# A change to a kernel

A Trainium2 kernel in raw Bass. Each change is traced through the code before it is run; then its result is given, and at the end why.

## The inputs

The reference program's inputs, by name, type and shape:

~~~text
x: float32 [32, 128, 144]
cond_1152: float32 [32, 144]
L0_cond_W_qkv: float32 [144, 432]
L0_cond_b_qkv: float32 [432]
L0_cond_W_proj: float32 [144, 144]
L0_cond_b_proj: float32 [144]
L0_cond_W_fc1: float32 [144, 576]
L0_cond_b_fc1: float32 [576]
L0_cond_W_fc2: float32 [576, 144]
L0_cond_b_fc2: float32 [144]
L0_cond_W_ada: float32 [144, 864]
L0_cond_b_ada: float32 [864]
L1_cond_w_adaln: float32 [144, 864]
L1_cond_b_adaln: float32 [864]
L1_cond_w_qkv: float32 [144, 432]
L1_cond_b_qkv: float32 [432]
L1_cond_w_proj: float32 [144, 144]
L1_cond_b_proj: float32 [144]
L1_cond_w_gate: float32 [144, 4]
L1_cond_w1: float32 [4, 144, 576]
L1_cond_b1: float32 [4, 576]
L1_cond_w2: float32 [4, 576, 144]
L1_cond_b2: float32 [4, 144]
L2_cond_ln1_w: float32 [144]
L2_cond_ln1_b: float32 [144]
L2_cond_wq: float32 [144, 144]
L2_cond_wk: float32 [144, 144]
L2_cond_wv: float32 [144, 144]
L2_cond_wo: float32 [144, 144]
L2_cond_wo_b: float32 [144]
L2_cond_ln2_w: float32 [144]
L2_cond_ln2_b: float32 [144]
L2_cond_fc1_w: float32 [144, 576]
L2_cond_fc1_b: float32 [576]
L2_cond_fc2_w: float32 [576, 144]
L2_cond_fc2_b: float32 [144]
L2_cond_ada_w: float32 [144, 864]
L2_cond_ada_b: float32 [864]
L3_cond_P: float32 [144, 64]
L3_cond_W: float32 [2016, 144]
L3_cond_b: float32 [2016]
~~~

## The kernel

This version passes the check below. Parts that the changes do not touch are left out, as marked.

~~~python
import numpy as np
import concourse.bass as bass
from concourse import mybir
from contextlib import ExitStack
F32 = mybir.dt.float32
F32R = mybir.dt.float32r
ALU = mybir.AluOpType
ACT = mybir.ActivationFunctionType
AX = mybir.AxisListType
NB, T, C = 32, 128, 144
NH, HD = 16, 9
LAYERS = 3
C0 = 128
C1 = C - C0 + 1
S3 = 3 * C1
XW = C0 + S3
G, HG, HP = 4, 4, 32
WQKV = 2 * G * 128 + C
WC = 3 * C
FF = 4 * C
NE = 4
EXPERTS = (1, NE, 1)
FTILES = ((5,), (5, 4, 5, 4), (5,))
FTOT = tuple(sum(f) for f in FTILES)
WM = (FF, NE * FF + NE, FF)
WMX = max(WM)
FT = 5
RSQRT_BITS = 0x5f3759df
HM_SLOT = ((13, 14, 15, 16, 17, 0, 1, 2, 3, 4), (13, 14, 15, 16, 17, 10, 11, 12, 0, 1, 2, 3, 4, 5, 6, 7, 8, 9))
MT = 4
NM = NB // MT
NP = NB // 2
NL = NP + MT // 2
RD = 64
# ... lines 35 to 38 left out
K_ID, K_MQ, K_MK, K_MH, K_MW, K_IOTA, K_EYE, K_SGN, K_LOW = 0, 128, 129, 130, 131, 132, 133, 197, 261
K_N = K_LOW + NE * NE
FWD, BWD = 15, 6
RADD = bass.bass_isa.ReduceOp.add
def wait(eng, sem, value):
    if isinstance(value, int) and value <= 0:
        return
    eng.wait_ge(sem, value)
def cut(start, size):
    return slice(start, start + size) if isinstance(start, int) else bass.ds(start, size)
def program(nc, d, out, gates_dram, skew_dram):
    ctx = ExitStack()
    with ctx:
        def sb(name, shape, dt=F32):
            return ctx.enter_context(nc.sbuf_tensor(name, shape, dt))
        def sem(name):
            return ctx.enter_context(nc.semaphore(name))
        X = sb("X", [128, NB * C])
        K = sb("K", [128, K_N])
        ident = K[:, K_ID:K_ID + 128]
# ... lines 59 to 66 left out
        col1 = sb("col1", [S3, LAYERS, 4, NB])
        lnc = sb("lnc", [128, 8])
        Ahi, Alo = sb("Ahi", [C0, WC], F32R), sb("Alo", [C0, WC], F32R)
        AW3 = sb("AW3", [128, WC], F32R)
        Mhi, Mlo = sb("Mhi", [C0, WMX], F32R), sb("Mlo", [C0, WMX], F32R)
        MW3 = sb("MW3", [128, WMX], F32R)
        wp0, wp1 = sb("wp0", [C0, 2, C]), sb("wp1", [128, 2, C])
# ... lines 74 to 91 stand in the diff
        BIG = sb("BIG", [128, 10240 + 2 * WMX])
        VAf = sb("VA", [128, 4 * NH * HP + 32])
        VA = VAf[:, 0:4 * NH * HP].rearrange("p (b h w) -> p b h w", b=4, h=NH)
        def V_heads(slot):
            half = 8 * HP + HD + 1
            return VAf[:, slot * NH * HP:slot * NH * HP + 2 * half].rearrange("p (j n) -> p j n", j=2)[:, :, 0:8 * HP]\
                .rearrange("p j (h w) -> p j h w", w=HP)[:, :, :, 0:HD]
# ... lines 99 to 101 left out
        oT = BIG[:, 5410:5922].rearrange("p (b n) -> p b n", b=2)
# ... lines 103 to 119 left out
        crow = A4[:, 0:LAYERS * XW].rearrange("p (l c) -> p l c", l=LAYERS)
# ... lines 121 to 124 left out
        qprod, qtau, qdiag = sb("qprod", [128, 2, C]), sb("qtau", [128, RD]), sb("qdiag", [128, RD])
        qs, qc = sb("qscalars", [128, 8]), sb("qexponents", [128, 2])
        qtree = [sb(f"qtree{n}", [128, 2, n]) for n in (72, 36, 18, 9, 4, 2, 1)]
        v_rows = skew_dram.rearrange("a b -> (a b)")[0:RD * C].rearrange("(k c) -> k c", c=C)
        QP = qprod[:, :, 0:2 * RD]
        QU, qupd = sb("QU", [128, 2, RD]), sb("qupdate", [128, C])
        SKH = RD * RD // 2
        SW0 = (BIG[:, 2560:2560 + SKH], BIG[:, RAW0 + 2 * WQKV:RAW0 + 2 * WQKV + SKH])
        SW1 = [w2f[:, FT * C + n * 512:FT * C + (n + 1) * 512] for n in range(4)]
        SW1 += [BIG[0:C1, 4608:5120], crow[0:C1, :, :].rearrange("p l c -> p (l c)")[:, 0:512],
                gate[0:C1, :, :].rearrange("p b c -> p (b c)")[:, 0:512], b2[0:C1, :, :].rearrange("p e c -> p (e c)")[:, 0:512]]
# ... lines 136 to 143 left out
        PS = [PSA[:, 0:512], PSA[:, 512:1024], PSB[:, 0:512], PSB[:, 512:1024]]
# ... lines 145 to 154 left out
            sem("columns_turned"), sem("columns_ready"))
        s_cln = sem("columns_steps")
        s_st0, s_var, s_ln = sem("first_stats"), sem("variance_ready"), sem("rstd_steps")
# ... lines 158 to 165 stand in the diff
        pv_done, ot_ev = sem("pv_done"), sem("ot_copied")
        otr_done, rs_done, norm_done = sem("o_back"), sem("rsum_done"), sem("o_normalised")
        ot2_done, oT_ev = sem("o_transposed"), sem("oT_copied")
# ... lines 169 to 176 left out
        g_tp, g_row = sem("router_product"), sem("router_rows_ready")
        m_gate = [sem("mlp_gate_loaded0"), sem("mlp_gate_loaded1")]
        q_ld, q_step, qr_done = sem("p_loaded"), sem("qr_step"), sem("u_ready")
        q_ps, q_at, q_row = sem("p_transposed"), sem("p_rows_ready"), [sem("column_broadcast0"), sem("column_broadcast1")]
# ... lines 181 to 187 left out
        def load_rows(eng, dst, rows, s):
            eng.dma_start(dst[0:C1 - 1, :], rows[C0:C, :]).then_inc(s, 16)
            eng.dma_start(dst[C1 - 1:C1, :], rows[C:C + 1, :]).then_inc(s, 16)
# ... lines 191 to 199 left out
        def n_h(l, mlp):
            return l * (NP + NM + 1) + mlp * (NP + 1)
# ... lines 202 to 209 left out
        def qkv_bank(pn, s):
            return PS[3 if pn % NP == 0 and s else 4]
        def turn_bank(pn, j):
            return PS[5 if j == 3 else 4]
        def tail_bank(b):
            return PS[3 if b == NB - 2 else 7]
        def compact(t, rows):
            qk = t[0:rows, 0:2 * G * 128].rearrange("p (h w) -> p h w", w=HP)[:, :, 0:HD]
# ... lines 218 to 223 stand in the diff
            sp.dma_start(ctmp[:, 0, :], d["cond_t"][0:C0, :]).then_inc(ld_cond, 16)
            sp.dma_start(ctmp[0:C - C0, 1, :], d["cond_t"][C0:C, :]).then_inc(ld_cond, 16)
            sp.dma_start(K[:, :], d["consts"]).then_inc(ld_cond, 16)
# ... lines 227 to 237 left out
            def load_wp(l):
                for n in range(NH):
                    h, at = 8 * (n % 2) + 4 * (n // 4 % 2) + 2 * (n // 8) + n // 2 % 2, HD * n
                    rows = max(0, min(HD, C0 - at))
                    if rows:
                        sp.dma_start(wp0[at:at + rows, l % 2, :], d[f"wp{l}"][HD * h:HD * h + rows, :]).then_inc(ld_wp, 16)
                    if rows < HD:
                        at = max(at, C0) - C0
                        sp.dma_start(wp1[at:at + HD - rows, l % 2, :], d[f"wp{l}"][HD * h + rows:HD * h + HD, :]).then_inc(ld_wp, 16)
                sp.dma_start(wp1[C - C0:C1, l % 2, :], d[f"wp{l}"][C:C + 1, :]).then_inc(ld_wp, 16)
# ... lines 248 to 252 left out
            sp.dma_start(lnc[0:S3, 4:8], d["ln_col"][C0:XW, :]).then_inc(ld_ln, 16)
# ... lines 254 to 257 left out
            for l in range(LAYERS):
# ... lines 259 to 288 left out
                if l == 1:
                    for s in range(2):
                        sp.dma_start(P0[s * RD:(s + 1) * RD, :].rearrange("i (n j) -> i n j", n=NHALF),
                                     skew_dram[s * NHALF:(s + 1) * NHALF, :].rearrange("n (i j) -> i n j", i=RD)).then_inc(sk_ld, 16)
# ... lines 293 to 313 left out
        def _(dve):
            V = nc.vector
            V.memset(sc1[:, :], 1.0).then_inc(s_silu, 1)
# ... lines 317 to 322 stand in the diff
            dve.wait_ge(s_silu, 2)
            V.reciprocal(ctmp[:, 2, :], ctmp[:, 2, :])
# ... lines 325 to 328 left out
            for q in range(4):
                last = V.memset(onec[q * NB:(q + 1) * NB, :], float(q % 2))
# ... lines 331 to 337 stand in the diff
                dve.wait_ge(va_set, 2)
                for j in range(2):
                    at = j * (HD + 1) + HD
                    V.memset(VA[:, :, 8 * j:8 * j + 8, at:at + 1], 1.0)
            def first_stats(q):
                dve.wait_ge(ld_x[q], 16)
                for b in range(8 * q, 8 * q + 8):
                    V.bn_stats(st6[:, b:b + 1, :], xb(b)).then_inc(s_st0, 1)
            def columns(l, ps):
                dve.wait_ge(s_ct, 1 if l == 0 else LAYERS)
                V.tensor_copy(col0[:, l, :, :], ps[:, 0:128].rearrange("p (k n) -> p k n", k=4))
                V.tensor_copy(col1[:, l, :, :], ps[0:S3, 128:256].rearrange("p (k n) -> p k n", k=4)).then_inc(s_cev, 1)
# ... lines 350 to 367 left out
            def qkv_split(l):
# ... lines 369 to 371 left out
                hi, lo, w3 = (t[:, 0:2 * C].rearrange("p (h w) -> p h w", w=HD) for t in (Ahi, Alo, AW3))
# ... lines 373 to 416 left out
            def deviations(l, mlp, part):
                for k in range(13):
                    deviation(l, mlp, part, k)
# ... lines 420 to 433 stand in the diff
                dve.wait_ge(y_read, ny + 1)
                V.tensor_tensor(xb(b), xb(b), ytmp[:, b % 2, :], ALU.add).then_inc(x_new, 1)
                dve.wait_ge(x_new, n + 1)
                dve.wait_ge(s_const, 1)
                V.bn_stats(st6[:, cut(b, 1), :], xb(b)).then_inc(res_done, 1)
# ... lines 439 to 452 stand in the diff
                                    PSA[:, :].rearrange("p (r g k) -> p r g k", r=2, g=G),
                                    AX.X, ALU.max, negate=True).then_inc(max_done, 1)
                def max_row(b, u):
                    dve.wait_ge(mt_done, NB * l + b + 1)
                    q = Q[:, u // 2, :, (u % 2) * 128:(u % 2) * 128 + 128]
                    V.tensor_tensor(q, q.bitcast(F32), PS[5][:, 0:128].rearrange("p (o n) -> p o n", o=1).broadcast_to([128, G, 128]),
# ... lines 459 to 462 left out
                def inverse_sums(b, u):
                    dve.wait_ge(otr_done, NB * l + b + 1)
                    V.reciprocal(rsum[:, u % 2, :].rearrange("p (s j) -> p s j", j=2), back_heads(b)[:, :, :, HD]).then_inc(rs_done, 1)
# ... lines 466 to 473 left out
                def pair(i, dev=None, stats=None, late=None):
                    def at(lag):
                        return 0 <= i - lag < NB // 2
                    def step(k):
# ... lines 478 to 544 left out
                def passage(rows, low, ones):
# ... lines 546 to 566 left out
            def mlp(l, nxt):
                if nxt:
                    next_pair, next_low, next_second, next_passage = nxt
                def mlp_rows(m, par, part=range(MT)):
                    for s in part:
                        normalise(MT * m + s, MT * par + s)
# ... lines 573 to 579 stand in the diff
                        rt[:, 0:16], rt[:, 16:80], rt[:, 80:144], rt[:, 144:160], rt[:, 160:176], rt[:, 176:192],
                        rt[:, 192:208], rt[:, 208:224], rt[:, 224:228], rt[:, 228:232], rt[:, 232:236], rt[:, 236:240],
                        rt[:, 240:256])
                    def q4(a):
                        return a.rearrange("p (s e j) -> p s e j", s=MT, e=NE)
                    lj = lg.rearrange("p (s o j) -> p s o j", s=MT, o=1).broadcast_to([128, MT, NE, NE])
                    le = lg.rearrange("p (s e o) -> p s e o", s=MT, o=1).broadcast_to([128, MT, NE, NE])
                    low = K[:, K_LOW:K_N].rearrange("p (o e j) -> p o e j", o=1, e=NE).broadcast_to([128, MT, NE, NE])
                    if not first:
                        dve.wait_ge(g_th, m + 1)
                        dve.wait_ge(g_steps, n0 + 10)
# ... lines 591 to 593 left out
                        dve.wait_ge(g_steps, n0 + 11)
                        V.tensor_tensor(cw, t0, t1, ALU.add).then_inc(g_steps, 1)
                        dve.wait_ge(g_steps, n0 + 12)
# ... lines 597 to 599 left out
                    dve.wait_ge(g_steps, n0 + 1)
                    V.tensor_tensor(q4(gt), lj, le, ALU.is_gt)
                    V.tensor_tensor(q4(eq), lj, le, ALU.is_equal).then_inc(g_steps, 1)
                    dve.wait_ge(g_steps, n0 + 2)
                    V.tensor_tensor(q4(eq), q4(eq), low, ALU.mult).then_inc(g_steps, 1)
                    dve.wait_ge(g_steps, n0 + 3)
                    V.tensor_tensor(gt, gt, eq, ALU.add).then_inc(g_steps, 1)
                    dve.wait_ge(g_steps, n0 + 4)
                    V.tensor_reduce(rk, gt.rearrange("p (a j) -> p a j", j=NE), AX.X, ALU.add).then_inc(g_steps, 1)
                    dve.wait_ge(g_steps, n0 + 5)
                    V.tensor_scalar(r0, rk, 0.0, 0.5, ALU.is_equal, ALU.mult)
                    V.tensor_scalar(r1, rk, 1.0, 0.5, ALU.is_equal, ALU.mult).then_inc(g_steps, 1)
                    dve.wait_ge(g_steps, n0 + 6)
# ... lines 613 to 673 left out
                def expert_sums(m, e, batches, gate_par=None, gr=None):
# ... lines 675 to 677 left out
                    for s in batches:
                        n = (n_unit(l) + EXPERTS[l] * m + e) * MT + s
                        ps = PS[6 + s % 2][:, 0:C]
# ... lines 681 to 701 left out
                def mlp_out(m, par, gr, part=range(MT)):
                    last_n = (n_unit(l) + EXPERTS[l] * (m + 1)) * MT
                    n0 = n_batch(l, 1) + MT * m
# ... lines 705 to 825 left out
            attentions = [attention(l) for l in range(LAYERS)]
            for l in range(LAYERS):
                pair, passage = attentions[l][0], attentions[l][3]
                rows, low, step, mlp_out = mlp(l, attentions[l + 1] if l + 1 < LAYERS else None)
# ... lines 830 to 860 left out
        def _(act):
            S = nc.scalar
# ... lines 863 to 870 left out
            def column_rows(l, ps):
                act.wait_ge(s_cps, l + 1)
                S.activation(crow[:, l, :], ps[:, 0:XW], ACT.Identity, bias=onec[:, 0:1]).then_inc(s_crow, 1)
            column_rows(0, PS[0])
            act.wait_ge(q_ps, 1)
            S.activation(QA[:, :], PS[6][:, 0:C], ACT.Copy).then_inc(q_at, 1)
# ... lines 877 to 881 left out
            def mlp_cast(l, q):
# ... lines 883 to 887 left out
                S.activation(Mhi[:, at], wr[:, at], ACT.Copy).then_inc(m_cast, 1)
                S.activation(MW3[0:S3, at], wr3[:, at], ACT.Copy).then_inc(m_cast, 1)
            def qkv_cast(l):
                wr, wr3 = raw(WQKV)
                act.wait_ge(ld_wq, 112 * (l + 1))
                wait(act, qkv_ps, NB * l)
                for t, (qk, v) in ((Ahi, compact(wr, C0)), (AW3[0:S3, :], compact(wr3, S3))):
                    S.activation(t[:, 0:2 * C].rearrange("p (h w) -> p h w", w=HD), qk, ACT.Copy)
                    S.activation(t[:, 2 * C:WC], v, ACT.Copy).then_inc(a_cast, 1)
            def setup_rest():
# ... lines 898 to 901 left out
                S.activation(gate_rows, PS[6][:, 0:GT], ACT.Copy).then_inc(s_gev, 1)
            def skew_copies():
                act.wait_ge(sk_ps, 2)
                for h in range(2):
                    S.activation(SV[:, h * 512:(h + 1) * 512], PS[2 + h][:, :], ACT.Copy).then_inc(sk_ev, 1)
# ... lines 907 to 919 stand in the diff
                    act.wait_ge(hf_ready, n_h(l, 0) + P + 1)
                    if P >= 2:
# ... lines 922 to 930 stand in the diff
                    wait(act, qk_turn, 4 * pn - 2 + 2 * s if pn else 0)
                    if n < 2:
# ... lines 933 to 946 stand in the diff
                    wait(act, s2_done, 4 * (pn - 2) + 2 * s + 2)
                    S.activation((Q, KK)[j % 2][:, pn % 2, :, s * 128:(s + 1) * 128],
                                 turn_bank(pn, j)[:, :].rearrange("p (g n) -> p g n", g=G), ACT.Copy).then_inc(qk_rd, 1)
                def exps(b, u, a):
                    act.wait_ge(s2_done, 2 * (NB * l + b) + 2 - a)
                    if b == 0:
                        wait(act, f2_done, n_unit(l) * MT)
                    if l == 1 and b == 0:
                        act.wait_ge(sk_st, 64)
                    wait(act, pv_done, NB * l + b - 1)
                    S.activation(PT[:, u % 2, a, :], PSB[:, :], ACT.Exp, scale=float(HD) ** -0.5).then_inc(exp_done, 1)
                def out_copy(b, u):
                    n = NB * l + b
                    act.wait_ge(pv_done, n + 1)
                    wait(act, otr_done, n - 1)
                    S.activation(OTs[:, u % 2, :], PS[6][:, 0:256], ACT.Copy).then_inc(ot_ev, 1)
                def oT_copy(b, u):
# ... lines 964 to 971 stand in the diff
                    e, o, pn = 2 * i, 2 * i + 1, NP * l + i
# ... lines 973 to 980 stand in the diff
                        oT_copy(e - 4, e % 2)
                    if last:
                        exps(o - 2, o % 2, 1)
                    if at(0):
                        qk_copy(pn, 2)
                    if at(1):
                        out_copy(e - 2, e % 2)
                    if at(0):
# ... lines 989 to 995 stand in the diff
                        oT_copy(o - 4, o % 2)
                    if at(-1):
                        qk_copy(pn + 1, 0)
# ... lines 999 to 1010 left out
                def passage(gelus, modulate, cast):
# ... lines 1012 to 1019 left out
                    gelus(0, 0, 0, range(1, 2))
                    modulate(1, range(2))
                    out_copy(b + 3, 1)
                    oT_copy(b + 2, 0)
                    gelus(0, 0, 0, range(2, 4))
# ... lines 1025 to 1038 stand in the diff
                gelu = ACT.Gelu if l == 2 else ACT.Gelu_apprx_tanh
                def mlp_modulate(m, part=range(MT)):
# ... lines 1041 to 1059 stand in the diff
                def gelus(m, par, e, part=None):
                    j0 = sum(FTILES[l][:e])
                    for j in range(j0, j0 + FTILES[l][e]) if part is None else part:
                        n = n_f1(l) + FTOT[l] * m + j
                        act.wait_ge(f1_done, n + 1)
                        if m:
                            wait(act, f2_done, (n_unit(l) + (4 * (m - 1) + 2 + e // 2 * 2 if l == 1 else m - 1)) * MT)
# ... lines 1067 to 1069 left out
                        slot = HM_SLOT[l % 2][j if l == 1 else 5 * par + j]
                        S.activation(hm[0:rows, slot, :], PS[(par * FTOT[l] + j) % 2][0:rows, :], gelu).then_inc(gelu_done, 1)
                def mlp_step(m, par):
# ... lines 1073 to 1076 left out
                    act.wait_ge(g_tp, m + 1)
                    S.activation(logits, PS[2][0:NE, :], ACT.Copy).then_inc(g_row, 1)
# ... lines 1079 to 1081 left out
                    S.activation(rt[:, 236:240], rt[:, 232:236], ACT.Tanh).then_inc(g_th, 1)
# ... lines 1083 to 1139 left out
            attentions = [attention(l) for l in range(LAYERS)]
            qkv_cast(0)
            for l in range(LAYERS):
                pair = attentions[l][0]
                gelus, modulate, cast, step = mlp(l, attentions[l + 1] if l + 1 < LAYERS else None)
                if l == 0:
                    pair(-2)
                    pair(-1)
                for i in range(NP):
# ... lines 1149 to 1155 stand in the diff
        def _(pe):
            mm = nc.tensor.matmul
            def column_products(l, ps):
                for src, s, first in ((AC0, sc0, True), (AC1, sc1, False)):
                    for kind in range(4):
                        last = mm(ps[kind * NB:(kind + 1) * NB, 0:XW], s[:, :], src[l][:, kind * XW:(kind + 1) * XW],
                                  start=first, stop=not first)
                last.then_inc(s_cps, 1)
            def columns_turn(l, ps):
                pe.wait_ge(s_crow, l + 1)
                nc.tensor.transpose(ps[:, 0:128], crow[:, l, 0:C0], ident)
                nc.tensor.transpose(ps[0:S3, 128:256], crow[:, l, C0:XW], ident).then_inc(s_ct, 1)
# ... lines 1168 to 1185 left out
            column_products(0, PS[0])
            pe.wait_ge(q_ld, 64)
# ... lines 1188 to 1196 stand in the diff
                        a, b = b, a
                    last = mm(o, a, b, start=(k == 0), stop=(k == 3))
                return last
            def attention(l):
                def turn(P, par):
                    pe.wait_ge(xh_ready, n_batch(l, 0) + 2 * P + (4 if P == NL - 1 else 2))
                    if P < 2:
                        wait(pe, hf_ready, n_h(l, 0) + P)
                    else:
                        pe.wait_ge(mrow, NB * l + 2 * P - 3)
# ... lines 1207 to 1213 stand in the diff
                    pe.wait_ge(h_ready, n_h(l, 0) + P + 1)
                    if P:
                        pe.wait_ge(qk_rd, 4 * pn - 1 + 3 * s)
                    else:
                        wait(pe, qk_rd, 4 * pn)
# ... lines 1219 to 1237 stand in the diff
                        wait(pe, max_done, 2 * (NB * l + b1) + a)
                    if b2 is not None:
                        pe.wait_ge(mrow, NB * l + b2 + 1)
                        wait(pe, exp_done, 2 * (NB * l + b2) + a)
                    for g in range(G):
                        for r in range(2):
                            if b1 is not None:
                                rows, q0, par = slice(HP * (2 * a + r), HP * (2 * a + r + 1)), (b1 % 2) * 128, b1 // 2 % 2
                                one = mm(PS[r][:, g * 128:(g + 1) * 128], Q[rows, par, g, q0:q0 + 128],
                                         KK[rows, par, g, q0:q0 + 128], start=True, stop=True)
                                if g == G - 1 and r == 1:
                                    one.then_inc(s1_done, 1)
# ... lines 1250 to 1256 left out
                def pv(b, u, a):
# ... lines 1258 to 1260 left out
                    if a == 1:
                        wait(pe, ot_ev, n)
                        pe.wait_ge(v_ev, n + 1)
# ... lines 1264 to 1296 left out
                def pair(i):
                    def at(lag):
                        return 0 <= i - lag < NB // 2
# ... lines 1300 to 1349 left out
                def passage(first, turn_rows):
# ... lines 1351 to 1360 left out
                    pe.wait_ge(h_ready, n_h(l, 0) + NL)
# ... lines 1362 to 1379 left out
            def mlp(l, nxt):
                if nxt:
                    next_pair, next_turn, next_product, next_qk, next_passage = nxt
                def turn_rows(m, par):
                    pe.wait_ge(xh_ready, n_batch(l, 1) + MT * (m + 1))
                    pe.wait_ge(hf_ready, n_h(l, 1) + m)
                    if m == 1:
                        pe.wait_ge(mrow, NB * (l + 1))
                        pe.wait_ge(qk_rd, 4 * NP * (l + 1))
# ... lines 1389 to 1395 stand in the diff
                    for j in range(j0, j0 + FTILES[l][e]) if part is None else (j0 + part,):
                        n = n_f1(l) + FTOT[l] * m + j
# ... lines 1398 to 1404 stand in the diff
                    k = at - (at > 4)
                    if not 0 < m < NM or at == 4 or k >= 4 + 2 * SQUARINGS:
# ... lines 1407 to 1415 left out
                    for half in range(2):
                        for n in range(NHALF // 2):
                            at = n * RD
                            for s in range(2):
                                rows, bank = slice(s * RD, (s + 1) * RD), (half + s) % 2
                                here = slice(bank * 512 + at, bank * 512 + at + RD)
                                last = mm(PS[2 + bank][rows, at:at + RD], a[rows, here], b[rows, here], start=True, stop=True)
                    last.then_inc(r_ps, 1)
# ... lines 1424 to 1430 stand in the diff
                        last = nc.tensor.transpose(PS[2][:, s * NE:(s + 1) * NE], logits[:, s * 128:(s + 1) * 128], ident[0:NE, 0:NE])
                    last.then_inc(g_ps, 1)
                def second(m, par, e, part=None):
                    t0 = (9 * e) // 2
                    pe.wait_ge(gelu_done, n_f1(l) + FTOT[l] * m + min(t0 + FT, FTOT[l]))
                    for s in range(MT) if part is None else (part,):
# ... lines 1437 to 1439 left out
                        wait(pe, acc_done, n - 1)
                        o = PS[6 + s % 2][:, 0:C]
                        for k in range(FT):
                            slot = HM_SLOT[l % 2][t0 + k if l == 1 else 5 * par + k]
# ... lines 1444 to 1447 left out
                def mlp_step(m, par):
                    if m:
                        pe.wait_ge(h_ready, n_h(l, 1) + m + 1)
# ... lines 1451 to 1554 left out
            attentions = [attention(l) for l in range(LAYERS)]
            for l in range(LAYERS):
                pair = attentions[l][0]
                first, turn_rows, step = mlp(l, attentions[l + 1] if l + 1 < LAYERS else None)
# ... lines 1559 to 1565 left out
                for i in range(NP):
                    if i == 0:
                        pe.wait_ge(va_zero, 2)
                        pe.wait_ge(va_set, 1 if l < 2 else 3)
                        wait(pe, gelu_done, n_f1(l))
                    if i == 1:
                        pe.wait_ge(ld_wp, 288 * (l + 1))
                        wait(pe, acc_done, n_unit(l) * MT)
# ... lines 1574 to 1586 left out
        def _(pool):
            R = nc.gpsimd
            for k in range(2):
                pool.dma_start(QP[:, 0, k * RD:(k + 1) * RD], d["P"][0:C0, :]).then_inc(q_ld, 16)
                pool.dma_start(QP[0:C - C0, 1, k * RD:(k + 1) * RD], d["P"][C0:C, :]).then_inc(q_ld, 16)
            R.memset(UT[:, RD:C], 0.0)
            R.memset(qc[:, 0:1], 0.5)
            R.memset(qc[:, 1:2], -1.0).then_inc(q_step, 1)
# ... lines 1595 to 1605 stand in the diff
                at = j * (HD + 1) + HD
                last = R.memset(VA[:, :, 8 * j:8 * j + 8, at:at + 1], 1.0)
            last.then_inc(va_zero, 1)
            pool.wait_ge(q_step, 2)
            pool.wait_ge(q_at, 1)
# ... lines 1611 to 1710 left out
        for kind in (0, 1, 3, 4):
# ... lines 1712 to 1746 left out
        at = (e % 2) * 64
# ... lines 1748 to 1772 left out
~~~

## The check

Each version is built for the chip and then run in the instruction-level simulator with its race detector on. The run must end, and the outputs must be finite and agree with the reference within bounds. A version can fail by a data race, a semaphore race, a deadlock, NaN or inf, wrong values, a read of memory that it has not written, or a refusal by the build. The simulator fills memory that was never written with NaN and refuses most reads of bytes that still belong to an earlier tile.

## Change 1, to the kernel above

~~~diff
--- before.py
+++ after.py
@@ -74,18 +74,26 @@
         A4 = sb("A4", [128, NHALF * RD])[:, :]
         w2 = sb("w2", [128, NE * FT, C])
         b2 = sb("b2", [128, NE, C])
-        xh = sb("xh", [128, 2 * MT, XW])
-        hf = sb("hf", [128, MT * 128])
-        hs = sb("hs", [S3, MT * 128])
-        hshi = sb("hshi", [S3, MT * 128], F32R)
-        hhi, hlo = sb("hhi", [128, 2, MT * 128], F32R), sb("hlo", [128, 2, MT * 128], F32R)
+        xh = sb("xh", [128, 2 * MT, C + 1])
+        HB = MT * 128
+        hfs = sb("hfs", [128, 2 * HB])
+        hhs = sb("hhs", [128, 3 * HB], F32R)
+        hlo = sb("hlo", [128, 2, HB], F32R)
         h3 = sb("h3", [128, 2, MT * 128], F32R)
         Q = sb("Q", [128, 2, G, 256], F32R)
         KK = sb("KK", [128, 2, G, 256], F32R)
-        qtf = sb("qt", [128, 2 * 2 * NH * HP + HP], F32R)
-        qt = qtf[:, 0:2 * 2 * NH * HP].rearrange("p (s k h w) -> p s k h w", s=2, k=2, h=NH)
-        qt_dup = [qtf[:, at:at + 2 * 521].rearrange("p (k r) -> p k r", k=2)[:, :, 0:NH * HP]
-                  .rearrange("p k (h w) -> p k h w", h=NH)[:, :, :, 0:HD] for at in (HD, 2 * NH * HP + HD)]
+        QS = NH * HP
+        QK = QS + HP
+        qtf = sb("qt", [128, 2 * (QK + QS) + 2 * HP], F32R)
+        def qt_heads(s, q_at, k_at, width):
+            step, at = QK + k_at - q_at, s * (QK + QS) + q_at
+            return qtf[:, at:at + 2 * step].rearrange("p (k r) -> p k r", k=2)[:, :, 0:QS]\
+                .rearrange("p k (h w) -> p k h w", h=NH)[:, :, :, 0:width]
+        qt_high = [qt_heads(s, 0, HD, 2 * HD) for s in range(2)]
+        qt_low = [qt_heads(s, 2 * HD, 0, HD) for s in range(2)]
+        def qt_block(s, k, g):
+            at = s * (QK + QS) + k * QK + g * HG * HP
+            return qtf[:, at:at + HG * HP]
         gate = sb("gate", [128, 4, C])
         ytmp = sb("ytmp", [128, 2, C])
         mgate = sb("mgate", [128, 2, MT * C])
@@ -158,8 +166,8 @@
         xh_ready, xt_done = sem("xh_ready"), sem("xt_done")
         hf_ready, hhi_ready, h_ready = sem("hf_ready"), sem("hhi_ready"), sem("h_ready")
         qkv_ps, qk_hi, qk_lo, v_ev, va_set = (sem("qkv_product"), sem("qk_high"), sem("qk_low"), sem("v_ready"), sem("va_set"))
-        h3_set, va_zero = sem("h3_set"), sem("values_cleared")
-        qk_turn, qk_rd, qk_dup, qt_set = sem("qk_turned"), sem("qk_ready"), sem("qk_doubled"), sem("qt_set")
+        h3_set, va_zero, s_hfs = sem("h3_set"), sem("values_cleared"), sem("modulated_cleared")
+        qk_turn, qk_rd, qt_set = sem("qk_turned"), sem("qk_ready"), sem("qt_set")
         s1_done, max_done = sem("s1_done"), sem("max_done")
         mt_done, mrow = sem("max_transposed"), sem("max_row_written")
         s2_done, exp_done = sem("s2_done"), sem("exp_done")
@@ -218,6 +226,15 @@
             return qk, t[0:rows, 2 * G * 128:WQKV]
         def xb(b, lo=0, hi=C):
             return X[:, cut(b * C + lo, hi - lo)]
+        def pair_at(P):
+            if P >= NP:
+                n0 = 256 * (P - NP)
+                return (n0, HB + n0), (n0, HB + n0)
+            return ((0, 256), (256, HB)) if P % 2 == 0 else ((HB + 256, HB), (2 * HB, HB + 256))
+        def group_at(par):
+            return ((0, HB), (0, HB)) if par == 0 else ((HB, 0), (2 * HB, HB))
+        def tail(slot):
+            return xh[:, slot, C0:C + 1].rearrange("p (o c) -> p o c", o=1).broadcast_to([128, 3, C1])
         block = ctx.enter_context(nc.Block())
         @block.sync
         def _(sp):
@@ -317,6 +334,7 @@
             V.memset(AW3[:, :].bitcast(F32), 0.0)
             V.memset(wp1[:, :, :], 0.0).then_inc(s_const, 1)
             V.memset(xh[:, :, :], 1.0)
+            V.memset(hfs[:, :], 0.0).then_inc(s_hfs, 1)
             dve.wait_ge(s_e, 2)
             V.tensor_scalar(ctmp[:, 2, :], ctmp[:, 2, :], 1.0, None, ALU.add)
             V.tensor_scalar(ctmp[0:C - C0, 3, :], ctmp[0:C - C0, 3, :], 1.0, None, ALU.add).then_inc(s_silu, 1)
@@ -331,7 +349,6 @@
             last.then_inc(s_const, 1)
             def constant_parts():
                 V.memset(nmax, 0.0)
-                V.memset(oT[:, :, :], 0.0)
                 V.memset(oq[:, :, C:C + 1], 1.0).then_inc(va_set, 1)
             def values_clear():
                 V.memset(VA[:, :, :, :], 0.0).then_inc(va_set, 1)
@@ -420,14 +437,12 @@
                 dve.wait_ge(s_ln, 10 * rstd_part(l, mlp, part) + 10)
             def normalise(b, slot):
                 mu, rs = mean[:, cut(b, 1)], rstd[:, cut(b, 1)]
-                V.tensor_scalar(xh[:, slot, 0:C0], xb(b, 0, C0), mu, rs, ALU.subtract, ALU.mult)
-                tail = xh[:, slot, C0:XW].rearrange("p (k c) -> p k c", k=3)[:, :, 0:C1 - 1]
-                src = xb(b, C0, C).rearrange("p (o c) -> p o c", o=1).broadcast_to([128, 3, C1 - 1])
-                V.tensor_scalar(tail, src, mu, rs, ALU.subtract, ALU.mult).then_inc(xh_ready, 1)
-            def low_parts(par, n0, n1):
-                V.tensor_tensor(hlo[:, par, n0:n1], hf[:, n0:n1], hhi[:, par, n0:n1].bitcast(F32), ALU.subtract)
-                V.scalar_tensor_tensor(h3[0:S3, par, n0:n1], hshi[:, n0:n1].bitcast(F32), K[0:S3, K_MH:K_MH + 1], hs[:, n0:n1],
-                                       ALU.mult, ALU.add).then_inc(h_ready, 1)
+                V.tensor_scalar(xh[:, slot, 0:C], xb(b), mu, rs, ALU.subtract, ALU.mult).then_inc(xh_ready, 1)
+            def low_parts(at, par, n0, n):
+                (f, t), (hi, thi) = at
+                V.tensor_tensor(hlo[:, par, n0:n0 + n], hfs[:, f:f + n], hhs[:, hi:hi + n].bitcast(F32), ALU.subtract)
+                V.scalar_tensor_tensor(h3[0:S3, par, n0:n0 + n], hhs[0:S3, thi:thi + n].bitcast(F32), K[0:S3, K_MH:K_MH + 1],
+                                       hfs[0:S3, t:t + n], ALU.mult, ALU.add).then_inc(h_ready, 1)
             def gated(y_ps, g, b):
                 V.tensor_tensor(ytmp[:, b % 2, :], y_ps, g, ALU.mult).then_inc(y_read, 1)
             def added(ny, n, b):
@@ -439,14 +454,11 @@
             def attention(l):
                 def h_second(P):
                     dve.wait_ge(hhi_ready, n_h(l, 0) + P + 1)
-                    n0 = 256 * (P == NP + 1)
-                    low_parts(0 if P >= NP else P % 2, n0, n0 + 256)
+                    low_parts(pair_at(P), 0 if P >= NP else P % 2, 256 * (P == NP + 1), 256)
                 def qk_low(pn, s):
-                    dve.wait_ge(v_ev, 2 * pn + s + 1)
+                    dve.wait_ge(qk_hi, 2 * pn + s + 1)
                     ps = qkv_bank(pn, s)[:, 0:2 * C].rearrange("p (k h w) -> p k h w", k=2, h=NH)
-                    for k, at in ((0, 2 * HD), (1, HD)):
-                        last = V.tensor_tensor(qt[:, s, k, :, at:at + HD], ps[:, k], qt[:, s, k, :, 0:HD].bitcast(F32), ALU.subtract)
-                    last.then_inc(qk_lo, 1)
+                    V.tensor_tensor(qt_low[s], ps, qt_high[s][:, :, :, 0:HD].bitcast(F32), ALU.subtract).then_inc(qk_lo, 1)
                 def row_max(b, a):
                     dve.wait_ge(s1_done, 2 * (NB * l + b) + a + 1)
                     V.tensor_reduce(nmax.rearrange("p (s w) -> p s w", w=HP)[:, 2 * a:2 * a + 2, 3 * HD:3 * HD + G],
@@ -573,7 +585,7 @@
                 def mlp_low(m, par):
                     dve.wait_ge(hhi_ready, n_h(l, 1) + m + 1)
                     wait(dve, f1_done, n_f1(l) + FTOT[l] * (m - 1))
-                    low_parts(par, 0, 512)
+                    low_parts(group_at(par), par, 0, HB)
                 def router(m, first):
                     n0 = 12 * m
                     lg, gt, eq, rk, r0, r1, t0, t1, m0, m1, df, th, cw = (
@@ -907,13 +919,15 @@
             def attention(l):
                 def h_modulate(P):
                     act.wait_ge(xt_done, n_h(l, 0) + P + 1)
-                    wait(act, h_ready, n_h(l, 0) + P)
-                    n0, kind = 256 * (P == NP + 1), 2 * (P >= NP)
+                    wait(act, h_ready, n_h(l, 0) + (max(P - 1, 0) if P < NP else P))
+                    if n_h(l, 0) + P == 0:
+                        act.wait_ge(s_hfs, 1)
+                    (f, t), kind = pair_at(P)[0], 2 * (P >= NP)
                     for s in range(2):
                         b = (2 * P + s) % NB
-                        S.activation(hf[:, n0 + s * 128:n0 + (s + 1) * 128], PS[5][:, s * 128:(s + 1) * 128], ACT.Identity,
+                        S.activation(hfs[:, f + s * 128:f + (s + 1) * 128], PS[5][:, s * 128:(s + 1) * 128], ACT.Identity,
                                      scale=col0[:, l, kind + 1, b:b + 1], bias=col0[:, l, kind, b:b + 1])
-                        last = S.activation(hs[:, n0 + s * 128:n0 + (s + 1) * 128], PS[5][0:S3, 256 + s * 128:256 + (s + 1) * 128],
+                        last = S.activation(hfs[0:S3, t + s * 128:t + (s + 1) * 128], PS[5][0:S3, 256 + s * 128:256 + (s + 1) * 128],
                                             ACT.Identity, scale=col1[:, l, kind + 1, b:b + 1], bias=col1[:, l, kind, b:b + 1])
                     last.then_inc(hf_ready, 1)
                 def h_high(P):
@@ -922,9 +936,13 @@
                         act.wait_ge(qkv_ps, 2 * (NP * l + min(P, NP) - 1))
                     else:
                         wait(act, f1_done, n_f1(l) - FTOT[l - 1] * (1 - P))
-                    n0 = 256 * (P == NP + 1)
-                    S.activation(hhi[:, 0 if P >= NP else P % 2, n0:n0 + 256], hf[:, n0:n0 + 256], ACT.Copy)
-                    S.activation(hshi[:, n0:n0 + 256], hs[:, n0:n0 + 256], ACT.Copy).then_inc(hhi_ready, 1)
+                    (f, t), (hi, thi) = pair_at(P)
+                    if P >= NP:
+                        S.activation(hhs[:, hi:hi + 256], hfs[:, f:f + 256], ACT.Copy)
+                        S.activation(hhs[0:S3, thi:thi + 256], hfs[0:S3, t:t + 256], ACT.Copy).then_inc(hhi_ready, 1)
+                    else:
+                        S.activation(hhs[:, min(hi, thi):min(hi, thi) + 512], hfs[:, min(f, t):min(f, t) + 512], ACT.Copy)\
+                            .then_inc(hhi_ready, 1)
                 def qkv_high(pn, s):
                     n, ps = 2 * pn + s, qkv_bank(pn, s)
                     act.wait_ge(qkv_ps, n + 1)
@@ -933,14 +951,10 @@
                         act.wait_ge(qt_set, 2)
                     if pn % NP == 0:
                         act.wait_ge(va_zero, 1) if l < 2 else act.wait_ge(va_set, 2)
-                    src = ps[:, 0:2 * C].rearrange("p (k h w) -> p k h w", k=2, h=NH)
-                    S.activation(qt[:, s, :, :, 0:HD], src, ACT.Copy).then_inc(qk_hi, 1)
+                    src = ps[:, 0:2 * C].rearrange("p (k h o w) -> p k h o w", k=2, h=NH, o=1).broadcast_to([128, 2, NH, 2, HD])
+                    S.activation(qt_high[s].rearrange("p k h (o w) -> p k h o w", o=2), src, ACT.Copy).then_inc(qk_hi, 1)
                     S.activation(V_heads(n % 4), ps[:, 2 * C:WC].rearrange("p (j h w) -> p j h w", j=2, h=8), ACT.Copy)\
                         .then_inc(v_ev, 1)
-                def qk_double(pn, s):
-                    n = 2 * pn + s
-                    act.wait_ge(qk_hi, n + 1)
-                    S.activation(qt_dup[s], qt[:, s, :, :, 0:HD].bitcast(F32), ACT.Copy).then_inc(qk_dup, 1)
                 def qk_copy(pn, j):
                     s, n = j // 2, 4 * pn + j
                     act.wait_ge(qk_turn, n + 1)
@@ -964,8 +978,7 @@
                     n = NB * l + b
                     act.wait_ge(ot2_done, n + 1)
                     wait(act, y_done, n - 1)
-                    S.activation(oT[:, u % 2, 0:128], tail_bank(b)[:, 0:128], ACT.Copy)
-                    S.activation(oT[0:C1, u % 2, 128:256], tail_bank(b)[0:C1, 128:256], ACT.Copy).then_inc(oT_ev, 1)
+                    S.activation(oT[:, u % 2, :], tail_bank(b)[:, 0:256], ACT.Copy).then_inc(oT_ev, 1)
                 def pair(i, rest=None):
                     def at(lag):
                         return 0 <= i - lag < NB // 2
@@ -973,8 +986,6 @@
                     last = 0 <= o - 2 < NB
                     if 0 <= i + 1 < NL:
                         h_high(i + 1)
-                    if at(0):
-                        qk_double(pn, 1)
                     if rest:
                         rest()
                     if at(2):
@@ -989,7 +1000,6 @@
                         qk_copy(pn, 3)
                     if at(-1):
                         qkv_high(pn + 1, 0)
-                        qk_double(pn + 1, 0)
                     if last:
                         exps(o - 2, o % 2, 0)
                     if 0 <= o - 4 < NB:
@@ -1025,14 +1035,13 @@
                     modulate(1, range(2, MT))
                     oT_copy(b + 3, 1)
                     cast(1, 1)
-                return pair, h_modulate, h_high, qkv_high, qk_double, qk_copy, passage
+                return pair, h_modulate, h_high, qkv_high, qk_copy, passage
             def mlp(l, nxt):
                 if nxt:
-                    next_pair, next_modulate, next_high, next_qkv_high, next_double, next_copy, next_passage = nxt
+                    next_pair, next_modulate, next_high, next_qkv_high, next_copy, next_passage = nxt
                 def next_first():
                     for s in range(2):
                         next_qkv_high(NP * (l + 1), s)
-                    next_double(NP * (l + 1), 0)
                     for j in range(2):
                         next_copy(NP * (l + 1), j)
                     next_modulate(1)
@@ -1041,19 +1050,20 @@
                     if part[0] == 0:
                         act.wait_ge(xt_done, n_h(l, 1) + m + 1)
                         wait(act, h_ready, n_h(l, 1) + m)
+                    f, t = group_at(m % 2)[0]
                     for s in part:
                         b, at = MT * m + s, slice(s * 128, (s + 1) * 128)
-                        S.activation(hf[:, at], PS[5][:, at], ACT.Identity,
+                        S.activation(hfs[:, f + s * 128:f + (s + 1) * 128], PS[5][:, at], ACT.Identity,
                                      scale=col0[:, l, 3, cut(b, 1)], bias=col0[:, l, 2, cut(b, 1)])
-                        last = S.activation(hs[:, at], PS[4][0:S3, at], ACT.Identity,
+                        last = S.activation(hfs[0:S3, t + s * 128:t + (s + 1) * 128], PS[4][0:S3, at], ACT.Identity,
                                             scale=col1[:, l, 3, cut(b, 1)], bias=col1[:, l, 2, cut(b, 1)])
                     if part[-1] == MT - 1:
                         last.then_inc(hf_ready, 1)
                 def mlp_cast_h(m, par):
                     act.wait_ge(hf_ready, n_h(l, 1) + m + 1)
                     wait(act, f1_done, n_f1(l) + FTOT[l] * (m - 1))
-                    S.activation(hhi[:, par, :], hf[:, :], ACT.Copy)
-                    S.activation(hshi[:, :], hs[:, :], ACT.Copy).then_inc(hhi_ready, 1)
+                    hi = par * HB
+                    S.activation(hhs[:, hi:hi + 2 * HB], hfs[:, :], ACT.Copy).then_inc(hhi_ready, 1)
                 def mlp_high(m, par):
                     mlp_modulate(m)
                     mlp_cast_h(m, par)
@@ -1149,7 +1159,7 @@
                     pair(i, rest=setup_rest if l == 0 and i == 0 else None)
                     if i in (2, 3, 4, 5):
                         mlp_cast(l, i - 2)
-                attentions[l][6](gelus, modulate, cast)
+                attentions[l][5](gelus, modulate, cast)
                 for m in range(NM + 2 * (l == LAYERS - 1)):
                     step(m, m % 2)
         @block.tensor
@@ -1188,9 +1198,10 @@
             nc.tensor.transpose(PS[6][:, 0:C0], QP[:, 0, :], ident)
             nc.tensor.transpose(PS[6][:, C0:C], QP[0:C - C0, 1, :], ident[0:C - C0, 0:C - C0]).then_inc(q_ps, 1)
             columns_turn(0, PS[1])
-            def split_product(o, weights, w, par, n0, n, weights_moving=False):
+            def split_product(o, weights, w, hi, par, n0, n, weights_moving=False):
                 high, low, stacked = weights
-                pairs = ((high[:, w], hhi[:, par, n0:n0 + n]), (low[:, w], hhi[:, par, n0:n0 + n]),
+                hhi = hhs[:, hi + n0:hi + n0 + n]
+                pairs = ((high[:, w], hhi), (low[:, w], hhi),
                          (high[:, w], hlo[:, par, n0:n0 + n]), (stacked[:, w], h3[:, par, n0:n0 + n]))
                 for k, (a, b) in enumerate(pairs):
                     if weights_moving:
@@ -1207,7 +1218,7 @@
                     for s in range(2):
                         slot = 2 * par + s
                         nc.tensor.transpose(PS[5][:, s * 128:(s + 1) * 128], xh[:, slot, 0:C0], ident)
-                        last = nc.tensor.transpose(PS[5][0:S3, 256 + s * 128:256 + (s + 1) * 128], xh[:, slot, C0:XW], ident)
+                        last = nc.tensor.transpose(PS[5][0:S3, 256 + s * 128:256 + (s + 1) * 128], tail(slot), ident)
                     last.then_inc(xt_done, 1)
                 def qkv_product(P, s):
                     pn = NP * l + P
@@ -1219,19 +1230,19 @@
                         pe.wait_ge(a_split, 2 * l + 2)
                         if l == 1 and s == 1:
                             pe.wait_ge(sk_ev, 2)
-                    split_product(qkv_bank(pn, s)[:, 0:WC], (Ahi, Alo, AW3), slice(0, WC), P % 2, s * 128, 128,
+                    split_product(qkv_bank(pn, s)[:, 0:WC], (Ahi, Alo, AW3), slice(0, WC), pair_at(P)[1][0], P % 2, s * 128, 128,
                                   weights_moving=True).then_inc(qkv_ps, 1)
                 def qk_turned(P, j):
                     pn, s = NP * l + P, j // 2
                     pe.wait_ge(qk_lo, 2 * pn + s + 1)
-                    pe.wait_ge(qk_dup, 2 * pn + s + 1)
+                    pe.wait_ge(v_ev, 2 * pn + s + 1)
                     if j == 1 or j == 2:
                         pe.wait_ge(qk_rd, 4 * pn + j)
                     elif j == 3:
                         pe.wait_ge(mrow, NB * l + 2 * P) if P else pe.wait_ge(hf_ready, n_h(l, 0) + 2)
                     for g in range(G):
                         last = nc.tensor.transpose(turn_bank(pn, j)[:, g * 128:(g + 1) * 128],
-                                                   qt[:, s, j % 2, 4 * g:4 * g + 4, :].rearrange("p h w -> p (h w)").bitcast(F32), ident)
+                                                   qt_block(s, j % 2, g).bitcast(F32), ident)
                     last.then_inc(qk_turn, 1)
                 def scores(b1, b2, a):
                     if b1 is not None:
@@ -1389,7 +1400,7 @@
                     for s in range(MT):
                         slot = MT * par + s
                         nc.tensor.transpose(PS[5][:, s * 128:(s + 1) * 128], xh[:, slot, 0:C0], ident)
-                        last = nc.tensor.transpose(PS[4][0:S3, s * 128:(s + 1) * 128], xh[:, slot, C0:XW], ident)
+                        last = nc.tensor.transpose(PS[4][0:S3, s * 128:(s + 1) * 128], tail(slot), ident)
                     last.then_inc(xt_done, 1)
                 def first(m, par, e, part=None):
                     j0 = sum(FTILES[l][:e])
@@ -1398,7 +1409,7 @@
                         wait(pe, gelu_done, n - 1)
                         rows = 64 if l != 1 and j == 4 else 128
                         w0 = 128 * j
-                        split_product(PS[(par * FTOT[l] + j) % 2][0:rows, :], (Mhi, Mlo, MW3), slice(w0, w0 + rows), par, 0, 512)\
+                        split_product(PS[(par * FTOT[l] + j) % 2][0:rows, :], (Mhi, Mlo, MW3), slice(w0, w0 + rows), group_at(par)[1][0], par, 0, 512)\
                             .then_inc(f1_done, 1)
                 def exponent(m, w):
                     at = 3 * (m - 1) + w
@@ -1424,7 +1435,7 @@
                 def router(m, par):
                     if m > 1:
                         pe.wait_ge(r_ev, 6 if m == 2 else n_exp(min(3 * (m - 1) - 1, 4 + 2 * SQUARINGS) - 1))
-                    split_product(PS[2][0:NE, :], (Mhi, Mlo, MW3), slice(NE * FF, WM[1]), par, 0, 512).then_inc(g_tp, 1)
+                    split_product(PS[2][0:NE, :], (Mhi, Mlo, MW3), slice(NE * FF, WM[1]), group_at(par)[1][0], par, 0, 512).then_inc(g_tp, 1)
                 def router_turn(m):
                     pe.wait_ge(g_row, m + 1)
                     for s in range(MT):
@@ -1595,11 +1606,13 @@
             pool.wait_ge(ld_cond, 48)
             R.tensor_scalar(UT[:, 0:RD], K[:, K_SGN:K_SGN + RD], 0.0, None, ALU.is_equal).then_inc(q_step, 1)
             R.memset(h3[:, :, :].bitcast(F32), 0.0).then_inc(h3_set, 1)
-            R.memset(qt[:, :, :, :, :].bitcast(F32), 0.0).then_inc(qt_set, 1)
+            R.memset(qtf[:, :].bitcast(F32), 0.0).then_inc(qt_set, 1)
             R.memset(VA[:, :, :, :], 0.0).then_inc(va_zero, 1)
             pool.wait_ge(qt_set, 1)
             for g in range(G):
-                last = R.memset(qt[:, :, 1, HG * g:HG * g + HG, 3 * HD + g:3 * HD + g + 1].bitcast(F32), 1.0)
+                for s in range(2):
+                    one = qt_block(s, 1, g).rearrange("p (h w) -> p h w", h=HG)[:, :, 3 * HD + g:3 * HD + g + 1]
+                    last = R.memset(one.bitcast(F32), 1.0)
             last.then_inc(qt_set, 1)
             pool.wait_ge(va_zero, 1)
             for j in range(2):
~~~

### Trace

1. Hunks in the diff's order.
- Buffers: `xh` goes from 179 to 145 columns per slot. `hf`/`hs` become `hfs`, `hhi`/`hshi` become `hhs`. `qtf` is re-laid with `qt_high`, `qt_low` and `qt_block`.
- Semaphores: `qk_dup` goes, `s_hfs` comes.
- Helpers `pair_at`, `group_at`, `tail`.
- DVE: a memset of `hfs`; the memset of `oT` is gone; `normalise` is one instruction; `low_parts` is re-addressed; `qk_low` is one instruction and waits on `qk_hi`, not `v_ev`.
- ACT: `h_modulate` has a looser `h_ready` wait; `h_high` is one cast for P < 16; `qkv_high` writes both high copies; `qk_double` is gone; `oT_copy` is one [128, 256] copy; the MLP casts are merged.
- PE: transposes of `tail(slot)`; `split_product` takes `hi`; `qk_turned` waits on `v_ev` in place of `qk_dup`.
- Pool: memsets over the new `qtf`.

2. Space per partition. `xh` falls from 8·179·4 = 5728 to 4640 bytes. `hf`+`hs`+`hshi`+`hhi` was 10240, and `hfs`+`hhs` is 4096+6144 = 10240. `qtf` grows from 2080 to 2176 words, +384 bytes. The total shrinks by 704 bytes, so space closes.

3. `xh` contents. `V.memset(xh[:, :, :], 1.0)` writes column 144, and `normalise` writes 0:144. `tail` reads columns 128..144 three times with step 0: 16 values and a one per copy, the old 3×17 order. The result has 51 rows = S3. Values are the same. The operand is [128, 3, 17] rather than two-dimensional; the partition is still dim 0 and the later steps are inside the row, so the access is representable. How the builder counts its columns is not shown.

4. `hfs`/`hhs` addresses.
- Even P: f=0, t=256, hi=256, thi=512; the cast takes `hfs[0:512]` to `hhs[256:768]`, which matches both pairs.
- Odd P: f=768, t=512, hi=1024, thi=768; `hfs[512:1024]` to `hhs[768:1280]`, which matches.
- P=16: 0/512 in both; P=17: 256/768 in both, giving group 0 at hi 0:512.
- Group 1: f=512, t=0, hi=1024, thi=512; the cast from `hhs[512]` puts t at 512 and f at 1024, which matches.
- The largest index is 1536, in bounds. Rows 51..127 of a t range are read by the full cast. They were cleared by the `hfs` memset, and `act.wait_ge(s_hfs, 1)` stands before the first ACT write, so nothing unwritten is read.

5. Is `max(P - 1, 0)` too loose? At P=2, `h_ready` ≥ base+1 means `low_parts(0)` is done, and P=2 rewrites only `hfs[0:512]`, used by pair 0. Pair 1 holds 512:1024. P=16 and P=17 keep the full wait; they touch both halves. P=0 and P=1 of a later layer wait for all earlier low parts. The looser wait closes.

6. `hhs` reuse. `h_high(P)`, P ≥ 2, waits `qkv_ps` ≥ 2(16l+P−1), so pair P−2 has been multiplied. P=17 writes hi 256:512 (pair 14, done by the `min(P, NP)` wait) and thi 768:1024 (pair 15, whose low part is done). For the next layer, P=0 writes 256:768: group 0's hi, free after `f1_done` through m=6, and m=7's thi, free by `h_ready`. P=1 overlaps 1024:1280 and waits for all `f1_done`. MLP m=2 writes 0:1024 and leaves group 1's hi alone. These all close.

7. `qtf`. With QK=544, q of s=0 is 0:512 and k is 544:1056; s=1 starts at 1056. `qt_high`: step 553, so q holds the high part at 0:18 of each head and k at 9:27. `qt_low`: step 526, so q low is at 18 and k low at 544+0. Terms by position: qh·kl, qh·kh, ql·kh, the same three as before. The ones at 27+g stay clear of them. The furthest slice ends at 1056+1106 = 2162 < 2176. Layout closes.

8. `qkv_high` operand: [128, 2, 16, 2, 9], four free dims. The destination's last two are contiguous, and the source's first two merge (144 = 16·9). The Trainium skill's SBUF page describes an operand as a start address and step/count pairs of a 4-D layout, with partitions counted separately. No printed line refuses it; a limit specific to this instruction is not stated, so a small risk remains.

9. `oT_copy` reads `tail_bank(b)[:, 0:256]` on 128 partitions, where it used to read only 17 rows in columns 128:256. Who writes rows 17..127 there? The lines of the back and second transposes are left out, so this cannot be settled. If written and finite, the zero rows of `wp1` (`V.memset(wp1[:, :, :], 0.0)`) remove them, which also excuses the missing memset of `oT`.

10. Waits around the qkv bank. ACT in `qkv_high`: first the copy from `ps[:, 0:288]` with `.then_inc(qk_hi, 1)`, then the copy from `ps[:, 2 * C:WC]`, columns 288:432, with `.then_inc(v_ev, 1)`. Both read `qkv_bank(pn, s)`, bank 4 (or 3 for a layer's first s=1). DVE in `qk_low` now does `dve.wait_ge(qk_hi, 2 * pn + s + 1)` and reads `ps` columns 0:288 of the same bank.

11. First trip, pn=0, s=0. `qkv_ps` reaches 1, ACT's first copy completes and `qk_hi` becomes 1. ACT goes straight on to the V copy out of bank 4. DVE is released by the same value 1 and reads bank 4. Does anything make one wait for the other? `qk_low`'s only wait is `qk_hi`; the V copy has no wait between it and the first copy. So the two reads are free to run together.

12. Different columns do not separate them. The Trainium skill's PSUM page says ScalarE and VectorE on one bank × quadrant at once collide, two reads included and disjoint columns included, and the readers mostly get wrong data. Here both cover all four quadrants. The old wait on `v_ev` put DVE behind the second ACT read; the new code moves `v_ev` to PE in `qk_turned`, which protects only the overwriting of the bank.

13. The same occurs for every pn and s. At pn=5, s=1, `qk_hi` = 12 releases DVE while the V copy that raises `v_ev` to 12 may be reading. No later wait helps, since PE's wait on `v_ev` comes after both.

14. Removed `qk_dup`: its ACT writes are now inside the `qk_hi` instruction, and PE's `qk_lo` wait implies `qk_hi`. `qt_set` still precedes the first write. No count is left over, so no deadlock appears.

15. Weighing: addressing, semaphore counts and values close. The open points are the rows in step 9 and the operand forms in steps 3 and 8. The printed fault is the unordered same-bank access by ACT and DVE, reachable from the first pair. It is two reads, so a pass remains possible if the detector needs a write. The forecast is a PSUM bank conflict, reported as a data race.

Verdict before the run: it fails with a data race (chance of passing: 39 in 100).

### Result

The version was refused by the build.

~~~text
AssertionError: matmul: the stationary operand (lhsT) lowers to [[1160, 128], [0, 3], [1, 17]], which must be a [K, M] pattern with exactly one free dimension (got 3 dims including the partition dim); slice or rearrange lhsT so its free dims merge (the compiler back end: "RHS AP can only have one free dimension")
  line 1165, in program: @block.tensor
  line 1571, in _: pair(-2)
  line 1350, in pair: turn(i + 2, i % 2)
  line 1221, in turn: last = nc.tensor.transpose(PS[5][0:S3, 256 + s * 128:256 + (s + 1) * 128], tail(slot), ident)
~~~

## Trying a fix

The build refuses `tail(slot)`, the input of the transpose in `turn`, as the stationary operand `[[1160, 128], [0, 3], [1, 17]]`: 1160 is 8 slots of 145 columns, and step 0 counted three times cannot merge with step 1 counted 17 times. The change's `tail` helper and the narrower `xh` set it off. `turn_rows` has the same slip. The repair must supply 51 stored columns per slot, so `xh` returns to `XW`, `tail` becomes a plain slice and `normalise` writes the three copies; mending the helper covers both transposes. The refusal also hid the fault of trace steps 11 and 12: `qk_low` waits on `qk_hi` and can read the bank beside ACT's V copy. Waiting on `v_ev` orders both reads.

~~~diff
--- before.py
+++ after.py
@@ -75,5 +75,5 @@
         w2 = sb("w2", [128, NE * FT, C])
         b2 = sb("b2", [128, NE, C])
-        xh = sb("xh", [128, 2 * MT, C + 1])
+        xh = sb("xh", [128, 2 * MT, XW])
         HB = MT * 128
         hfs = sb("hfs", [128, 2 * HB])
@@ -235,5 +235,5 @@
             return ((0, HB), (0, HB)) if par == 0 else ((HB, 0), (2 * HB, HB))
         def tail(slot):
-            return xh[:, slot, C0:C + 1].rearrange("p (o c) -> p o c", o=1).broadcast_to([128, 3, C1])
+            return xh[:, slot, C0:XW]
         block = ctx.enter_context(nc.Block())
         @block.sync
@@ -438,5 +438,8 @@
             def normalise(b, slot):
                 mu, rs = mean[:, cut(b, 1)], rstd[:, cut(b, 1)]
-                V.tensor_scalar(xh[:, slot, 0:C], xb(b), mu, rs, ALU.subtract, ALU.mult).then_inc(xh_ready, 1)
+                V.tensor_scalar(xh[:, slot, 0:C0], xb(b, 0, C0), mu, rs, ALU.subtract, ALU.mult)
+                copies = tail(slot).rearrange("p (k c) -> p k c", k=3)[:, :, 0:C1 - 1]
+                src = xb(b, C0, C).rearrange("p (o c) -> p o c", o=1).broadcast_to([128, 3, C1 - 1])
+                V.tensor_scalar(copies, src, mu, rs, ALU.subtract, ALU.mult).then_inc(xh_ready, 1)
             def low_parts(at, par, n0, n):
                 (f, t), (hi, thi) = at
@@ -457,5 +460,5 @@
                     low_parts(pair_at(P), 0 if P >= NP else P % 2, 256 * (P == NP + 1), 256)
                 def qk_low(pn, s):
-                    dve.wait_ge(qk_hi, 2 * pn + s + 1)
+                    dve.wait_ge(v_ev, 2 * pn + s + 1)
                     ps = qkv_bank(pn, s)[:, 0:2 * C].rearrange("p (k h w) -> p k h w", k=2, h=NH)
                     V.tensor_tensor(qt_low[s], ps, qt_high[s][:, :, :, 0:HD].bitcast(F32), ALU.subtract).then_inc(qk_lo, 1)
~~~

Both tail transposes now take 51 adjacent columns, one free dimension, and `xh_ready` still counts one per batch. The `v_ev` wait is the old one and cannot close a cycle on printed lines. Space is the new risk: `xh` regains 1088 bytes, leaving 384 more per partition than the passing kernel, whose slack is not printed. The five-dimensional `qkv_high` operand and the unseen rows read by `oT_copy` remain open, so a pass is only somewhat likely. Chance of passing: 55 in 100.

The patched version was refused by the build.

~~~text
AssertionError: ran out of SBUF while allocating tensor qupdate (dt.float32[128, 144]); need 576B, have 416B (base=228928, top=229344)
  line 1786, in kernel: program(nc, d, out, gates_dram, skew_dram)
  line 138, in program: QU, qupd = sb("QU", [128, 2, RD]), sb("qupdate", [128, C])
  line 53, in sb: return ctx.enter_context(nc.sbuf_tensor(name, shape, dt))
~~~

### A second try, on top of the first

The stationary-operand cause is not refuted: the build now stops earlier, at the space risk forecast for the first patch, so `turn` is not reached again. `qupdate` needs 576 bytes and finds 416, with base 228928 and top 229344. Restoring `xh` left one growth over the passing kernel: `qtf`, 2176 words instead of 2080, or 384 bytes. Without it 800 bytes would be free here, and 224 after `qupdate`. The extra words are the pads in `QK` and at the end, which keep the step of `qt_low` above 512. Ordering the blocks q0, q1, k0, k1 gives steps 1033 and 1006 without pads, so 2080 words hold both single-instruction views. Trimming only 160 bytes could starve left-out allocations; restoring the full 384 matches the passing total.

~~~diff
--- before.py
+++ after.py
@@ -84,14 +84,14 @@
         KK = sb("KK", [128, 2, G, 256], F32R)
         QS = NH * HP
-        QK = QS + HP
-        qtf = sb("qt", [128, 2 * (QK + QS) + 2 * HP], F32R)
+        qtf = sb("qt", [128, 4 * QS + HP], F32R)
         def qt_heads(s, q_at, k_at, width):
-            step, at = QK + k_at - q_at, s * (QK + QS) + q_at
-            return qtf[:, at:at + 2 * step].rearrange("p (k r) -> p k r", k=2)[:, :, 0:QS]\
+            step, at = 2 * QS + k_at - q_at, s * QS + q_at
+            base = max(0, at + QS - step)
+            return qtf[:, base:base + 2 * step].rearrange("p (k r) -> p k r", k=2)[:, :, at - base:at - base + QS]\
                 .rearrange("p k (h w) -> p k h w", h=NH)[:, :, :, 0:width]
         qt_high = [qt_heads(s, 0, HD, 2 * HD) for s in range(2)]
         qt_low = [qt_heads(s, 2 * HD, 0, HD) for s in range(2)]
         def qt_block(s, k, g):
-            at = s * (QK + QS) + k * QK + g * HG * HP
+            at = (2 * k + s) * QS + g * HG * HP
             return qtf[:, at:at + HG * HP]
         gate = sb("gate", [128, 4, C])
~~~

Every size now sums to the passing kernel's total, so allocation should finish. The high views end at 2066 and the low views at 2012 and 2048, inside 2080; for s=1 low q lands on 530 and low k on 1536. The address ranges of s=0 and s=1 now interleave without sharing a word, which only a coarse race detector would mind. The `qkv_high` operand form and the rows read by `oT_copy` remain the larger doubts. Chance of passing: 66 in 100.

The patched version passed the check.

The pass bears out the three stored copies in each slot and the regained 384 bytes; the patched version was not run on a chip. It cures the refusal but gives up the narrow `xh`, the single-instruction `normalise` and the overlap of `qk_low` with the V copy. No run tested the `v_ev` wait alone. The second try credits the pads at the end with the step of `qt_low` too, but only those in `QK` kept it above 512; `4 * QS + HP` still keeps 32 words at the end, since the slices of `qt_high` reach 2066. No printed line now waits on `qk_hi`.

## Why change 1 failed

A TensorE transpose computes `in.T @ identity`, so the data is the stationary operand, and its free dims must merge into one. These two dims would merge only if the outer step equalled the inner step times the inner count, which is 17 here against an outer step of 0. The first rule is in the Trainium skill's TensorE page, the limit in the message. Before the change, `normalise` wrote the copies into memory.

The second refusal has its own rule: all buffers together must fit a partition. The narrower `xh` had paid for the wider `qtf`.

On a chip. The build refuses this version, so no program exists and nothing reaches a chip.

The trace in hindsight. Step 3 went wrong. It saw that the operand "is [128, 3, 17] rather than two-dimensional", then concluded "so the access is representable" from the general rule on partitions, and left the builder's view as "not shown". It never asked which operand of the matmul a transposed tensor becomes. The passing kernel's three written copies were a warning that the repeat had to be in memory. Step 15 listed this as an open point and ranked it below a fault that needs a run; a build refusal is met first.

Step 2's total holds, but it rests on the narrower `xh`. Once that was taken back, the growth of `qtf` no longer fitted.

Steps 10 to 13 concern another matter: `qk_low` waiting on `qk_hi` while the V copy reads the same bank. The patched version has the `v_ev` wait, and no version with the `qk_hi` wait was built far enough to run, so the check's answer to it is unknown. The wide operand of step 8 and the full copy of step 9 remain in the patched version, and it passed.

To carry over. When a change feeds a broadcast view to a TensorE transpose, work out its lowered steps: the data is the stationary operand, and its free dims must merge into one, which a step-0 repeat of several columns cannot do. When such a view had saved space, recount the total before storing the copies again.
